# A change to a kernel

A Trainium2 kernel in raw Bass. Each change is traced through the code before it is run; then its result is given, and at the end why.

## The inputs

From the reference program:

~~~python
kernel_name = 'mk_decoder_preln_d4_seqx_r8_1f1ff6'
~~~

The reference program's inputs, by name, type and shape:

~~~text
x: float32 [8, 256, 128]
ctx_1024: float32 [8, 512, 128]
mask_BxSxS2_ik1: int32 [8, 256, 512]
mask_SxS2_ik0: int32 [256, 512]
L0_attn_wq: float32 [128, 1024]
L0_attn_wk_down: float32 [128, 64]
L0_attn_wv_down: float32 [128, 64]
L0_attn_wk_up: float32 [32, 128]
L0_attn_wv_up: float32 [32, 128]
L0_attn_wo: float32 [1024, 128]
L0_xattn_w_q: float32 [128, 128]
L0_xattn_w_k: float32 [128, 128]
L0_xattn_w_v: float32 [128, 128]
L0_xattn_w_o: float32 [128, 128]
L0_ffn_gate_w: float32 [16, 128]
L0_ffn_w1: float32 [16, 128, 512]
L0_ffn_w2: float32 [16, 512, 128]
L1_attn_Wq: float32 [8, 128, 16]
L1_attn_bq: float32 [8, 16]
L1_attn_Wk: float32 [8, 128, 16]
L1_attn_bk: float32 [8, 16]
L1_attn_Wv: float32 [8, 128, 16]
L1_attn_bv: float32 [8, 16]
L1_attn_Wc2q: float32 [8, 16, 8]
L1_attn_bc2q: float32 [8, 8]
L1_attn_Wo: float32 [128, 128]
L1_attn_bo: float32 [128]
L1_attn_g1: float32 [128]
L1_attn_beta1: float32 [128]
L1_attn_g2: float32 [128]
L1_attn_beta2: float32 [128]
L1_attn_W1: float32 [128, 512]
L1_attn_b1: float32 [512]
L1_attn_Wm: float32 [512, 8]
L1_attn_bm: float32 [8]
L1_attn_Wqo: float32 [8, 512]
L1_attn_bqo: float32 [512]
L1_attn_W2: float32 [512, 128]
L1_attn_b2: float32 [128]
L1_xattn_Wq: float32 [128, 128]
L1_xattn_bq: float32 [128]
L1_xattn_Wk: float32 [128, 128]
L1_xattn_bk: float32 [128]
L1_xattn_Wv: float32 [128, 128]
L1_xattn_bv: float32 [128]
L1_xattn_Wo: float32 [128, 128]
L1_xattn_bo: float32 [128]
L1_ffn_gate_query: float32 [16, 128]
L1_ffn_log_temp: float32 []
L1_ffn_w1: float32 [16, 128, 512]
L1_ffn_b1: float32 [16, 512]
L1_ffn_w2: float32 [16, 512, 128]
L1_ffn_b2: float32 [16, 128]
L2_attn_Wq: float32 [128, 1024]
L2_attn_Wkv: float32 [128, 512]
L2_attn_Wo: float32 [1024, 128]
L2_attn_bo: float32 [128]
L2_xattn_Wq: float32 [128, 128]
L2_xattn_bq: float32 [128]
L2_xattn_Wk: float32 [128, 128]
L2_xattn_bk: float32 [128]
L2_xattn_Wv: float32 [128, 128]
L2_xattn_bv: float32 [128]
L2_ffn_gate_w: float32 [8, 128]
L2_ffn_expert_gate: float32 [8, 352, 128]
L2_ffn_expert_up: float32 [8, 352, 128]
L2_ffn_expert_down: float32 [8, 128, 352]
L2_ffn_shared_gate: float32 [352, 128]
L2_ffn_shared_up: float32 [352, 128]
L2_ffn_shared_down: float32 [128, 352]
L3_attn_Wa: float32 [3072, 128]
L3_attn_Wout_w: float32 [128, 1024]
L3_attn_Wout_b: float32 [128]
L3_xattn_Wq: float32 [128, 128]
L3_xattn_bq: float32 [128]
L3_xattn_Wk: float32 [128, 128]
L3_xattn_bk: float32 [128]
L3_xattn_Wv: float32 [128, 128]
L3_xattn_bv: float32 [128]
L3_xattn_Wo: float32 [128, 128]
L3_xattn_bo: float32 [128]
L3_ffn_router_w: float32 [32, 128]
L3_ffn_router_b: float32 [32]
L3_ffn_weights1: float32 [32, 128, 32]
L3_ffn_bias1: float32 [32, 32]
L3_ffn_weights2: float32 [32, 32, 128]
L3_ffn_bias2: float32 [32, 128]
~~~

## The kernel

This version passes the check below. Parts that the changes do not touch are left out, as marked.

~~~python
import concourse.bass as bass
from concourse import mybir
from concourse.alu_op_type import AluOpType as ALU
from contextlib import ExitStack
import struct
import numpy as np
F32 = mybir.dt.float32
BF16 = mybir.dt.bfloat16
I32 = mybir.dt.int32
U32 = mybir.dt.uint32
ACT = mybir.ActivationFunctionType
AX = mybir.AxisListType.X
P = 128
B = 8
S = 256
QT = S // P
NT = B * QT
KX = 512
EPS = 1e-5
# ... lines 20 to 26 stand in the diff
MASKED = -1e30
KEPT_A = 3968
KEPT_X = 1800
class Step:
    def __init__(self, sem, per_pass):
        self.sem, self.per_pass = sem, per_pass
# ... lines 33 to 38 left out
        self.sem, self.per_batch = sem, per_batch
def wait_tally(eng, tally, b, k):
    if b * tally.per_batch + k > 0:
        eng.wait_ge(tally.sem, b * tally.per_batch + k)
# ... lines 43 to 70 left out
        self.sem = ctx.enter_context(nc.semaphore(name + "_weights_ahead"))
# ... lines 72 to 87 left out
def plan_cross(a, cfg):
# ... lines 89 to 93 left out
    a.take("w_o", [1, P])
# ... lines 95 to 100 left out
def plan_rows(a, cfg):
    nkc, heads, kd = cfg["kchunks"], cfg["chunks"] * P // cfg["kd"], cfg["kd"]
    if cfg.get("latent"):
        a.take("q_turned", [heads, P])
        a.take("k_up", [kd])
        a.take("v_up", [kd])
        a.take("o_heads", [heads, P])
# ... lines 108 to 122 left out
def plan_fidelity(a, cfg):
# ... lines 124 to 132 left out
    a.take("w_o", [2, P])
    for n, shape in (("rows", [4, P]), ("w_1t", [4, P]), ("w_qot", [4, P]), ("w_2", [4, P]), ("b_2", [P])):
        a.take("tail_" + n, shape, loaded=False)
def attention_cross(nc, x_sb, const, w, cfg, ahead):
    H, HD, KT = 16, 8, KX // P
    qk_bias, out_bias, masked = cfg.get("qk_bias"), cfg.get("out_bias"), cfg.get("masked")
    scale = cfg["scale"]
    GH = 4
    GROUPS = H // GH
    HALF = H // 2
    T_BANKS, S_SLOTS = 3, 2
# ... lines 144 to 163 stand in the diff
        both.append(("t", (u, 0), off))
        both += places.get((s, 1), [])
        both.append(("t", (u, 1), off))
# ... lines 167 to 175 stand in the diff
    with ExitStack() as ctx:
        sb = lambda n, s, d=F32: ctx.enter_context(nc.sbuf_tensor(cfg["name"] + n, s, d))
        ps = lambda n, s, d=F32: ctx.enter_context(nc.psum_tensor(cfg["name"] + n, s, d))
        sem = Semaphores(nc, ctx, cfg["name"])
        w_q, w_k, w_v, w_o = (ahead.tiles[n] for n in ("w_q", "w_k", "w_v", "w_o"))
# ... lines 181 to 193 left out
        xn = sb("xn", [P, QT, P])
        xT = sb("xT", [P, S])
        whole = {"q": sb("q_whole", [P, S]), "k": sb("k_whole", [P, KX])}
        rest = {"q": sb("q_rest", [P, S]), "k": sb("k_rest", [P, KX])}
# ... lines 198 to 204 stand in the diff
        v = sb("v", [P, 2, KT, H, 32])
        mx = sb("mx", [P, QT, H])
        mrest = sb("mrest", [P, QT, H])
        mparts = sb("mparts", [P, QT, 8, H], BF16)
        m_rows = sb("m_rows", [P, 2, S], BF16)
# ... lines 210 to 213 left out
        headsT = sb("headsT", [P, S])
        ps_s = ps("ps_s", [P, S_SLOTS, 2, BANK])
        ps_t = ps("ps_t", [P, T_BANKS, BANK])
        ps_o = ps("ps_o", [P, 2, S])
        tally = lambda n, per_batch: Tally(sem(n), per_batch)
        cleared, filled, two_made = sem("cleared"), sem("filled"), sem("two_made")
        mask_loaded, mask_made = sem("mask_loaded"), sem("mask_made")
# ... lines 221 to 237 stand in the diff
            wait_tally(eng, full[o[0]], o[2], place_in(o[0], o[1]) + 1)
        def wait_out(eng, o):
            wait_tally(eng, out[o[0]], o[2], place_in(o[0], o[1]) + 1)
        def t_bank(o):
            return ps_t[:, t_place[o] % T_BANKS, :]
        def s_bank(o):
            return ps_s[:, s_place[o] % S_SLOTS]
        def outputs(g):
            return ps_o[:, g % 2, :]
        def split(eng, name, steps, b):
# ... lines 248 to 256 left out
        with nc.Block() as block:
            @block.sync
            def _(sp):
# ... lines 260 to 264 left out
                for kind, k, b in order:
                    par = b % 2
                    if kind == "ln" and b >= 2:
                        wait_out(sp, ("v", 0, b - 2))
                        sp.dma_start(sources[:, par, :], w["ctxT"][b]).then_inc(src_loaded.sem, 16)
                    if kind == "split":
                        wait_tally(sp, q_split, b, 4)
                        sp.dma_start(q_dram[0:3].rearrange("i p k -> p i k"), parts["q"][:]).then_inc(q_stored.sem, 16)
                        sp.dma_start(q_dram[3:5].rearrange("i p k -> p i k"), parts["q"][:, 0:2, :]).then_inc(q_stored.sem, 16)
                        wait_tally(sp, k_split, b, 4)
                        sp.dma_start(k_dram[:].rearrange("i p k -> p i k"), parts["k"][:]).then_inc(k_stored.sem, 16)
# ... lines 276 to 284 stand in the diff
                            wait_tally(sp, full["t"], b - 2, 2 * QUARTER * (k + 1))
                        elif k == 0:
                            sp.wait_ge(filled, 2 * (b + 1))
                        wait_tally(sp, q_stored, b, 32)
                        for a in range(3):
                            sp.dma_start(q_stack[24 * a:24 * a + 24, par, heads],
                                         q_dram[a:a + 3].rearrange("i (d h) k -> (i d) h k", h=H)[:, heads]
                                         ).then_inc(stacked[k].sem, 16)
                        wait_tally(sp, k_stored, b, 16)
                        for a in range(3):
                            sp.dma_start(k_stack[24 * a:24 * a + 24, par, heads],
                                         k_dram[:].rearrange("i (d h) k -> (i d) h k", h=H)[:, heads]
                                         ).then_inc(stacked[k].sem, 16)
            @block.gpsimd
            def _(pool):
                pool.memset(two_ones[:], ONE_PAIR).then_inc(two_made, 1)
                pool.memset(mparts[:], 0.0).then_inc(cleared, 1)
                for kind, k, b in order:
                    if kind == "ln":
# ... lines 304 to 309 left out
                    if kind == "x" and out_bias:
                        wait_tally(pool, ln_done, b + 1, 0)
                        rows = x_sb[:, b * QT:(b + 1) * QT, :]
                        pool.tensor_tensor(rows, rows, b_o[:].rearrange("p (a k) -> p a k", a=1).broadcast_to([P, QT, P]),
                                           ALU.add).then_inc(biased.sem, 1)
                    if kind == "split":
                        for quarter in stacked:
                            wait_tally(pool, quarter, b, 0)
                        if b > 0:
                            wait_out(pool, ("q", 0, b))
                            split(pool, "q", q_split, b)
                        wait_out(pool, ("k", 0, b))
                        split(pool, "k", k_split, b)
            @block.vector
            def _(dve):
                for o in order:
                    kind, k, b = o
                    par = b % 2
                    if kind == "ln":
# ... lines 329 to 336 left out
                    if kind == "ln_rest":
                        wait_tally(dve, ln_pool, b, 1)
                        wait_tally(dve, full["x"], b, 0)
# ... lines 340 to 342 left out
                    if kind == "split" and b == 0:
                        wait_out(dve, ("q", 0, b))
                        split(dve, "q", q_split, b)
# ... lines 346 to 353 left out
                    if kind == "s":
# ... lines 355 to 357 left out
                        if masked:
                            for t in range(QT):
                                span = s_bank(o)[:, t, :]
                                last = dve.tensor_tensor_reduce(span, span, mask_q[:, t, :], 1.0, 2 * MASKED, ALU.add, ALU.max,
                                                                accum_out=mx[:, t, k:k + 1])
                        else:
                            last = dve.tensor_reduce(mx[:, :, k], s_bank(o), AX, ALU.max)
                        last.then_inc(out["s"].sem, 1)
                    if kind == "negate":
                        hs = slice(HALF * k, HALF * (k + 1))
                        wait_tally(dve, out["s"], b, HALF * (k + 1))
                        if k == 0:
                            wait_tally(dve, full["m"], b, 0)
                        else:
                            wait_tally(dve, full["m"], b, 1)
                        dve.tensor_scalar(mparts[:, :, 0, hs], mx[:, :, hs], -1.0, None, ALU.mult).then_inc(m_steps.sem, 1)
                        wait_tally(dve, m_steps, b, 4 * k + 1)
                        dve.scalar_tensor_tensor(mparts[:, :, 1, hs], mx[:, :, hs], -1.0, mparts[:, :, 0, hs], ALU.mult,
                                                 ALU.subtract).then_inc(m_steps.sem, 1)
                        dve.scalar_tensor_tensor(mrest[:, :, hs], mx[:, :, hs], -1.0, mparts[:, :, 0, hs], ALU.mult,
# ... lines 378 to 387 stand in the diff
                            wait_tally(dve, pv_done, b - 1, 0)
                        for t in range(KT):
                            last = dve.tensor_tensor(v[:, par, t, :, 0:HD],
                                                     s_bank(o)[:, 0, t * P:(t + 1) * P].rearrange("p (h d) -> p h d", h=H),
                                                     b_v[:].rearrange("p (h d) -> p h d", h=H), ALU.add)
                        last.then_inc(out["v"].sem, 1)
                    if kind == "norm":
                        wait_full(dve, o)
                        blocks = s_bank(o).rearrange("p t (h c) -> p t h c", c=32)
                        dve.reciprocal(inverse[:], blocks[:, :, :, HD]).then_inc(inverted.sem, 1)
                        wait_tally(dve, inverted, b, 1)
                        wait_tally(dve, full["turned"], b, 0)
                        for t in range(QT):
                            last = dve.tensor_tensor(heads_out[:, t], blocks[:, t, :, 0:HD],
# ... lines 402 to 413 stand in the diff
                    lower = slice(P // 2, P)
                    for stack, words in ((q_stack, const["zero"]), (k_stack, two_ones)):
                        dst = stack[lower, par].rearrange("p h k -> p (h k)").bitcast(F32)
                        act.activation(dst, words[lower, 0:1].broadcast_to(list(dst.shape)), ACT.Copy).then_inc(filled, 1)
                act.wait_ge(two_made, 1)
                fill_stacks(0)
                for o in order:
                    kind, k, b = o
                    par = b % 2
                    if kind == "split" and b == 0:
                        fill_stacks(1)
                    if kind == "x":
                        wait_full(act, o)
                        act.activation(xT[:], t_bank(o)[:, 0:S], ACT.Copy).then_inc(out["x"].sem, 1)
                    if kind == "q":
# ... lines 429 to 432 left out
                        if qk_bias:
                            act.activation(whole["q"][:], t_bank(o)[:, 0:S], ACT.Identity, bias=b_q[:]).then_inc(out["q"].sem, 1)
                        else:
                            act.activation(whole["q"][:], t_bank(o)[:, 0:S], ACT.Copy).then_inc(out["q"].sem, 1)
                    if kind == "k":
                        wait_full(act, o)
                        wait_tally(act, k_split, b, 0)
                        if qk_bias:
                            act.activation(whole["k"][:], t_bank(o), ACT.Identity, bias=b_k[:]).then_inc(out["k"].sem, 1)
                        else:
                            act.activation(whole["k"][:], t_bank(o), ACT.Copy).then_inc(out["k"].sem, 1)
                    if kind == "v" and not qk_bias:
# ... lines 445 to 449 left out
                        act.activation(v[:, par, :, :, 0:HD], s_bank(o)[:, 0, :].rearrange("p (t h d) -> p t h d", t=KT, h=H),
                                       ACT.Copy).then_inc(out["v"].sem, 1)
                    if kind == "t":
                        u, j = k
                        wait_full(act, o)
                        read = H * b + u - RING
# ... lines 456 to 461 stand in the diff
                            wait_tally(act, full["norm"], b, 0)
# ... lines 463 to 469 stand in the diff
                for o in order:
                    kind, k, b = o
                    par = b % 2
                    if o in t_place and t_place[o] >= T_BANKS:
                        wait_out(pe, t_users[t_place[o] - T_BANKS])
                    if o in s_place and s_place[o] >= S_SLOTS:
                        wait_out(pe, s_users[s_place[o] - S_SLOTS])
                    if kind == "x":
                        if b == 0:
                            keep_clock(pe, const, t_bank(o), 10)
                        wait_tally(pe, ln_done, b + 1, 0)
                        for t in range(QT):
                            last = pe.transpose(t_bank(o)[:, t * P:(t + 1) * P], xn[:, t, :], const["ident"][:])
                        last.then_inc(full["x"].sem, 1)
                    if kind == "q":
# ... lines 485 to 487 left out
                        pe.matmul(t_bank(o)[:, 0:S], w_q, xT[:], start=True, stop=True).then_inc(full["q"].sem, 1)
                    if kind == "k":
                        if b >= 2:
                            wait_tally(pe, src_loaded, b - 2, 16)
                        pe.matmul(t_bank(o), w_k, sources[:, par, :], start=True, stop=True).then_inc(full["k"].sem, 1)
                    if kind == "v":
                        for t in range(KT):
                            last = pe.matmul(s_bank(o)[:, 0, t * P:(t + 1) * P], sources[:, par, t * P:(t + 1) * P], w_v, start=True, stop=True)
                        last.then_inc(full["v"].sem, 1)
                    if kind == "s":
                        if b == 0 and k == 0:
                            pe.wait_ge(cleared, 2)
                            keep_clock(pe, const, s_bank(o)[:, 0, :], 24)
                        if k % QUARTER == 0:
                            wait_tally(pe, stacked[k // QUARTER], b, 6 * 16)
                        for t in range(QT):
                            last = pe.matmul(s_bank(o)[:, t, :], q_stack[0:MAX_ROW, par, k, t * P:(t + 1) * P], k_stack[0:MAX_ROW, par, k, :],
                                             start=True, stop=True)
                        last.then_inc(full["s"].sem, 1)
# ... lines 507 to 513 stand in the diff
                        u, j = k
                        if j == 0 and u % HALF == 0:
                            if masked and b == 0 and u == 0:
                                pe.wait_ge(mask_made, 2)
                            wait_tally(pe, m_stacked[u // HALF], b, 16)
                        for t in (0, 1):
                            dst, kt = t_bank(o)[:, t * S:(t + 1) * S], 2 * j + t
                            last = pe.matmul(dst, k_stack[:, par, u, kt * P:(kt + 1) * P], q_stack[:, par, u, :], start=True, stop=not masked)
                            if masked:
                                last = pe.matmul(dst, const["ident_bf"][:], mask_k[:, kt, :], start=False, stop=True)
                        last.then_inc(full["t"].sem, 1)
                    if kind in ("values_first", "values_second"):
                        if kind == "values_first":
# ... lines 527 to 534 stand in the diff
                                h = GH * k + j
                                last = pe.matmul(outputs(k)[32 * j:32 * j + 32, :], v[:, par, t, h, :], p_ring[:, h % RING, t * S:(t + 1) * S],
                                                 start=(t == 0), stop=(t == KT - 1), skip_group_check=True)
                        if kind == "values_second":
                            last.then_inc(pv_done.sem, 1)
                    if kind == "norm":
                        wait_tally(pe, o_done, b, GROUPS)
                        for t in range(QT):
                            for g in range(GROUPS):
                                last = pe.transpose(s_bank(o)[:, t, g * P:(g + 1) * P], oT[:, g, t * P:(t + 1) * P], const["ident"][:])
                        last.then_inc(full["norm"].sem, 1)
                    if kind == "turned":
                        wait_out(pe, ("norm", 0, b))
                        for t in range(QT):
# ... lines 549 to 561 stand in the diff
    R = P // kd
    RS = cfg.get("group", R)
    GROUPS = R // RS
    U = C * GROUPS
    causal, rope, latent, out_bias = cfg.get("causal"), cfg.get("rope"), cfg.get("latent"), cfg.get("out_bias")
# ... lines 567 to 569 left out
    G = B * C
# ... lines 571 to 577 left out
    order = []
    def put(kind, b, k=0):
        if 0 <= b < B:
            order.append((kind, b, k))
    if latent:
        order.append(("absorb", 0, 0))
    for u in range(-2 * U, B * U + 2 * U + 1):
        b, part = divmod(u, U)
        first, second = cfg["slots"][part]
        ends = lambda i: i % GROUPS == GROUPS - 1
        put("scores", b, part)
        put("max", b, part)
        for kind, k, off in first:
            put(kind, b + off, k)
# ... lines 592 to 596 left out
        if ends(u - 1):
            put("inverse", *divmod((u - 1) // GROUPS, C))
        for kind, k, off in second:
            put(kind, b + off, k)
        if ends(u - 2):
            for kind in ("spread", "values", "outputs"):
                put(kind, *divmod((u - 2) // GROUPS, C))
    consumer = {"x": "act", "spread": "act", "y": "dve", "q": cfg["q_to"], "k": cfg["k_to"], "v": cfg["v_to"]}
    items = [o for o in order if o[0] in consumer]
# ... lines 606 to 616 left out
    with ExitStack() as ctx:
        sb = lambda n, s, d=F32: ctx.enter_context(nc.sbuf_tensor(name + n, s, d))
        ps = lambda n, s, d=F32: ctx.enter_context(nc.psum_tensor(name + n, s, d))
        sem = Semaphores(nc, ctx, name)
# ... lines 621 to 623 left out
        w_o = sb("w_o", [P, C, P])
# ... lines 625 to 659 left out
        inverted, widened = sem("inverted"), sem("widened")
        turn_full = sem("turn_full")
        copied = {"act": sem("act_copied"), "dve": sem("dve_copied")}
        pv_full, o_done, x_done = sem("pv_full"), sem("o_done"), sem("x_done")
# ... lines 664 to 693 left out
        with nc.Block() as block:
            @block.sync
            def _(sp):
                if ahead.own:
                    ahead.load(sp)
                if not latent:
                    sp.dma_start(w_o[:], w["w_o"]).then_inc(w_o_in, 16)
# ... lines 701 to 703 left out
            def _(pool):
                if out_bias:
                    ahead.loaded(pool)
                for o in order:
                    kind, b, k = o
                    if kind == "ln":
# ... lines 710 to 716 left out
                    if kind == "inverse":
                        g = b * C + k
                        pool.wait_ge(inverted, g + 1)
# ... lines 720 to 731 left out
            def _(dve):
                if rope:
                    ahead.loaded(dve)
                for o in order:
                    kind, b, k = o
                    g = b * C + k
                    if kind == "absorb":
                        dve.wait_ge(absorbed, 2)
                        dve.tensor_copy(w_o[:].rearrange("p c k -> p (c k)"), ps_s[:, 1, 0:C * P]).then_inc(absorb_out, 1)
                    if kind == "ln":
# ... lines 742 to 749 left out
                    if kind == "ln_rest":
# ... lines 751 to 791 left out
                    if kind == "inverse":
                        dve.wait_ge(exp_done, (g + 1) * R)
                        dve.reciprocal(inverse[:, g % SUM_RING], sums[:, g % SUM_RING]).then_inc(inverted, 1)
                    if kind == "outputs":
                        dve.wait_ge(pv_full, g + 1)
                        wait_taken(dve, ("spread", b, k))
                        dve.tensor_tensor(oT[:, b % 2, k, :], ps_o[:, 0:S], spread[:, g % 2, :], ALU.mult).then_inc(o_done, 1)
# ... lines 799 to 805 left out
            def _(act):
                for o in order:
                    kind, b, k = o
                    g = b * C + k
                    if kind == "absorb":
                        act.wait_ge(absorbed, 1)
                        act.activation(w_q[:], ps_s[:, 0, 0:C * P], ACT.Copy, scale=-cfg["scale"]).then_inc(absorb_out, 1)
                    if kind == "x":
                        wait_item(act, o)
                        act.activation(xT[:], item_bank(o)[:, 0:S], ACT.Copy).then_inc(took["act"], 1)
                    if kind in ("q", "k", "v") and consumer[kind] == "act":
                        dst, src, took_it = projected(act, o)
                        act.activation(dst, src, ACT.Copy, scale=cfg["q_scale"] if kind == "q" else 1.0).then_inc(took_it, 1)
# ... lines 819 to 828 left out
                    if kind == "turn":
                        for n, c, j, slot in heads_of(b, k):
                            if copy_engine(n) == "act":
# ... lines 832 to 834 left out
                                act.activation(probsT[:, n % T_RING, 0:used], ps_p[:, n % 2, 0:used], ACT.Copy).then_inc(copied["act"], 1)
                    if kind == "spread":
                        wait_item(act, o)
                        if g >= 2:
                            act.wait_ge(o_done, g - 1)
                        act.activation(spread[:, g % 2, :], item_bank(o)[:, 0:S], ACT.Copy).then_inc(took["act"], 1)
            @block.tensor
            def _(pe):
                ahead.loaded(pe)
                for o in order:
# ... lines 845 to 880 left out
                    if kind == "scores":
# ... lines 882 to 892 left out
                        for t in range(QT):
                            for n, c, j, slot in heads_of(b, k):
                                rows = slice(kd * j, kd * (j + 1))
                                last = pe.matmul(ps_s[:, n % s_banks, S * t:S * t + keys_of(t)], qT[rows, par, c, t * P:(t + 1) * P],
# ... lines 897 to 913 left out
                    if kind == "values":
# ... lines 915 to 918 left out
                        if g >= 1:
                            pe.wait_ge(o_done, g)
# ... lines 921 to 927 left out
                    if kind == "y":
                        pe.wait_ge(o_done, (b + 1) * C)
# ... lines 930 to 935 left out
def attention_masked(nc, x_sb, const, w, name, ahead):
# ... lines 937 to 941 left out
    order = []
    def put(kind, b, k=0):
        if 0 <= b < B:
            order.append((kind, b, k))
# ... lines 946 to 963 left out
    with ExitStack() as ctx:
        sb = lambda n, s, d=F32: ctx.enter_context(nc.sbuf_tensor(name + n, s, d))
        ps = lambda n, s, d=F32: ctx.enter_context(nc.psum_tensor(name + n, s, d))
        sem = Semaphores(nc, ctx, name)
# ... lines 968 to 990 left out
        copied, inverted, pv_full, x_done = sem("copied"), sem("inverted"), sem("pv_full"), sem("x_done")
# ... lines 992 to 997 left out
        with nc.Block() as block:
# ... lines 999 to 1023 left out
            def _(dve):
                for o in order:
# ... lines 1026 to 1060 left out
                    if kind == "values":
                        dve.wait_ge(exp_done, u + 1)
                        dve.reciprocal(inverse[:, par, k:k + 1], sums[:, par, k:k + 1]).then_inc(inverted, 1)
                        dve.wait_ge(pv_full, u + 1)
                        dve.wait_ge(inverted, u + 1)
                        rows = x_sb[:, b * QT + k, :]
# ... lines 1067 to 1069 left out
            def _(act):
                for o in order:
                    kind, b, k = o
                    u, par = b * QT + k, b % 2
                    if kind == "x":
                        wait_item(act, o)
                        act.activation(xT[:], ps_m[:, 0:S], ACT.Copy).then_inc(took["act"], 1)
# ... lines 1077 to 1094 left out
                    if kind == "turn":
# ... lines 1096 to 1098 left out
                        act.activation(probsT[:, u % 3, :], ps_p[:, u % 2, :], ACT.Copy).then_inc(copied, 1)
# ... lines 1100 to 1153 left out
    for _ in range(times):
        pe.matmul(bank, const["ones_bf"][:], wide, start=True, stop=True)
def normalize_all(nc, x_sb, xn, xT, const, name, to_dram=(), stored=None, loads=()):
    with ExitStack() as ctx:
        sb = lambda n, s, d=F32: ctx.enter_context(nc.sbuf_tensor(name + n, s, d))
        sem = Semaphores(nc, ctx, name)
# ... lines 1160 to 1165 left out
        turned, copied = sem("turned"), sem("copied")
        with nc.Block() as block:
# ... lines 1168 to 1191 left out
            def _(act):
                for c in range(4 if xT is not None else 0):
                    act.wait_ge(turned, 4 * (c + 1))
                    act.activation(xT[:, c * BANK:(c + 1) * BANK], ps_x[:, c, :], ACT.Copy).then_inc(copied, 1)
# ... lines 1196 to 1205 left out
def ffn_argmax_experts(nc, x_sb, const, w, cfg):
# ... lines 1207 to 1211 left out
    LN_PART, H_RING, LAG = NT // 2, 4, 2
    HALF = NT // 2
    BARRED = 1e30
    with ExitStack() as ctx:
        sb = lambda n, s, d=F32: ctx.enter_context(nc.sbuf_tensor(cfg["name"] + n, s, d))
        sem = Semaphores(nc, ctx, cfg["name"])
# ... lines 1218 to 1241 left out
        y_out, t_full, x_done, stored = sem("y_out"), sem("t_full"), sem("x_done"), sem("stored")
# ... lines 1243 to 1247 left out
        t_bank = ps[:, 7, :]
        logit_bank = lambda half: ps[:, 4 + 2 * half, 0:HALF * E].rearrange("p (t e) -> p t e", t=HALF)
        with nc.Block() as block:
# ... lines 1251 to 1270 left out
            def _(dve):
# ... lines 1272 to 1316 left out
                for blk in range(NB):
                    dve.wait_ge(t_full, blk + 1)
                    tiles = slice(blk * TB, (blk + 1) * TB)
                    dve.tensor_tensor(x_sb[:, tiles, :], x_sb[:, tiles, :], t_bank.rearrange("p (t d) -> p t d", t=TB), ALU.add).then_inc(
                        x_done, 1)
            @block.scalar
            def _(act):
                for c in range(NB):
                    act.wait_ge(x_turned, TB * (c + 1))
                    act.activation(xT[:, c * BANK:(c + 1) * BANK], ps[:, c, :], ACT.Copy).then_inc(x_copied, 1)
                def chosen(blk):
                    act.wait_ge(oh_full, blk + 1)
                    act.activation(ohT[:, blk * BANK:(blk + 1) * BANK], oh_bank(blk), ACT.Copy).then_inc(oh_out, 1)
# ... lines 1330 to 1332 left out
                for m in range(N):
# ... lines 1334 to 1341 left out
                    if done >= 0 and m - LAG - 2 == done * CH + CH - 1:
# ... lines 1343 to 1345 left out
                        act.activation(yT[:, done % 2, :], y_bank(done), ACT.Relu).then_inc(y_out, 1)
                act.wait_ge(h_read, N)
                act.wait_ge(t_full, NB - 2)
                act.activation(yT[:, (NB - 1) % 2, :], y_bank(NB - 1), ACT.Relu).then_inc(y_out, 1)
            @block.tensor
            def _(pe):
# ... lines 1352 to 1356 left out
                def turn_choice(blk):
                    pe.wait_ge(route, ROUTE * (blk * TB // HALF + 1))
# ... lines 1359 to 1372 left out
                def down(m):
                    blk, c = divmod(m, CH)
                    if c == 0:
                        if blk >= 2:
                            pe.wait_ge(y_out, blk - 1)
# ... lines 1378 to 1381 left out
                def turn_back(blk):
                    pe.wait_ge(y_out, blk + 1)
# ... lines 1384 to 1418 left out
def ffn_routed_experts(nc, x_sb, const, w, cfg, follow):
# ... lines 1420 to 1422 left out
    TILE = 2 * P
# ... lines 1424 to 1428 left out
    W_RING, Y_RING, H_RING, LN_PART, PART, LOAD_PART = 4, 4, 4, NT // 2, 4, 6
    LOADS = -(-SPARE // LOAD_PART)
    tables = const["tile_tables"]
    with ExitStack() as ctx:
        sb = lambda n, s, d=F32: ctx.enter_context(nc.sbuf_tensor(cfg["name"] + n, s, d))
        sem = Semaphores(nc, ctx, cfg["name"])
# ... lines 1435 to 1475 left out
        h_full, gate_out, h_out, y_full, y_out = (sem(n) for n in ("h_full", "gate_out", "h_out", "y_full", "y_out"))
# ... lines 1477 to 1485 left out
        t_bank = lambda n: ps[:, 4 + n % 2, 0:TILE]
        y_bank = lambda n: ps[:, 6 + n % 2, 0:2 * P]
        with nc.Block() as block:
# ... lines 1489 to 1511 left out
            def _(pool):
# ... lines 1513 to 1534 left out
                for s in range(SPARE):
                    pool.wait_ge(homes, 3 * (s // LOAD_PART + 1))
                    pool.wait_ge(y_out, FIRST + s + 1)
# ... lines 1538 to 1541 left out
                    if s + W_RING < SPARE:
                        pool.wait_ge(y_full, FIRST + s + 1)
                        fetch_weights(s + W_RING)
            @block.vector
            def _(dve):
# ... lines 1547 to 1627 left out
                def products(n):
                    for i, (c0, rows) in enumerate(parts):
                        m = HC * n + i
                        dve.wait_ge(gate_out, m + 1)
                        if i == 0 and n >= 2:
                            dve.wait_ge(y_full, n - 1)
                        dve.tensor_tensor(hid[0:rows, n % 2, i, :], gated[0:rows, m % H_RING, :], h_bank(m)[0:rows, TILE:2 * TILE],
                                          ALU.mult).then_inc(h_out, 1)
                def result(n):
                    dve.wait_ge(y_full, n + 1)
                    full = y_bank(n).rearrange("p (a d) -> p a d", a=2)
                    if n < FIRST:
                        dve.tensor_tensor(x_sb[:, 2 * n:2 * n + 2, :], x_sb[:, 2 * n:2 * n + 2, :], full, ALU.add).then_inc(y_out, 1)
# ... lines 1641 to 1644 left out
                    dve.tensor_copy(y[:, s % Y_RING], full).then_inc(y_out, 1)
# ... lines 1646 to 1662 left out
                dve.wait_ge(y_out, FIRST)
# ... lines 1664 to 1672 left out
            def _(act):
                for c in range(NT // 4):
                    act.wait_ge(x_turned, 4 * (c + 1))
                    act.activation(xT[:, c * BANK:(c + 1) * BANK], ps[:, c, :], ACT.Copy).then_inc(x_copied, 1)
                act.wait_ge(route, 2)
                act.activation(prob[:], logits[:], ACT.Exp).then_inc(exped, 1)
                for c in range(NT // 4):
                    part = slice(4 * c, 4 * c + 4)
                    act.activation(xn[:, 1, part, 0:P], xn[:, 0, part, 0:P], ACT.Copy).then_inc(doubled, 1)
                def gates(n):
                    for i, (c0, rows) in enumerate(parts):
# ... lines 1684 to 1687 left out
                        act.activation(gated[0:rows, m % H_RING, :], h_bank(m)[0:rows, 0:TILE], ACT.Silu).then_inc(gate_out, 1)
                def turned_copy(n):
# ... lines 1690 to 1692 left out
                    act.activation(slotsT[:, n % 2, :], t_bank(n), ACT.Copy).then_inc(rows_out, 1)
# ... lines 1694 to 1701 left out
            def _(pe):
# ... lines 1703 to 1744 left out
                def down(n):
                    wt = weights_of(n)
                    pe.wait_ge(h_out, HC * (n + 1))
                    if n >= 2:
                        pe.wait_ge(y_out, n - 1)
# ... lines 1750 to 1753 left out
                    last.then_inc(y_full, 1)
# ... lines 1755 to 1778 left out
def ffn_capacity_experts(nc, x_sb, const, w, cfg, follow):
    E, HID = 16, 512
    CAP = int(1.25 * NT * P / E)
    HC = HID // P
    PLACES = E * CAP
    HALF = CAP // 2
    PART, Y_RING, LN_PART = 4, 4, NT // 2
    PT = PLACES // P
    with ExitStack() as ctx:
        sb = lambda n, s, d=F32: ctx.enter_context(nc.sbuf_tensor(cfg["name"] + n, s, d))
        sem = Semaphores(nc, ctx, cfg["name"])
# ... lines 1790 to 1822 left out
        h_full, h_out, y_full, y_out = sem("h_full"), sem("h_out"), sem("y_full"), sem("y_out")
# ... lines 1824 to 1828 left out
        t_bank = lambda e: ps[:, 1 + e % 2, 0:CAP]
        h_bank = lambda e, k: ps[:, 4 + 2 * (e % 2) + k, 0:2 * CAP]
        y_bank = lambda e: ps[0:HALF, 3 * (e % 2), 0:2 * P]
        with nc.Block() as block:
# ... lines 1833 to 1851 left out
            def _(pool):
# ... lines 1853 to 1864 left out
                for e in range(E):
                    pool.wait_ge(homes, 3 * (e // PART + 1))
                    pool.wait_ge(y_out, e + 1)
# ... lines 1868 to 1872 left out
            def _(dve):
# ... lines 1874 to 1924 left out
                def turned_copy(e):
# ... lines 1926 to 1928 left out
                    dve.tensor_copy(slotsT[:, e % 2, :], t_bank(e)).then_inc(rows_out, 1)
# ... lines 1930 to 1940 left out
                for e in range(E):
# ... lines 1942 to 1945 left out
                    dve.wait_ge(y_full, e + 1)
                    if e >= Y_RING:
                        dve.wait_ge(y_stored[e % Y_RING], 32 * (e // Y_RING))
                    dve.tensor_copy(y[:, e % Y_RING], y_bank(e).rearrange("p (a d) -> p a d", a=2)).then_inc(y_out, 1)
# ... lines 1950 to 1955 left out
            def _(act):
                for c in range(NT // 4):
                    act.wait_ge(x_turned, 4 * (c + 1))
                    act.activation(xT[:, c * BANK:(c + 1) * BANK], ps[:, 4 + c, :], ACT.Copy).then_inc(x_copied, 1)
# ... lines 1960 to 1962 left out
                for n in range(E // PART):
                    act.dma_start(slots[:, 2 * PART * n:2 * PART * (n + 1), :],
                                  slot_dram[n * PART * CAP:(n + 1) * PART * CAP].rearrange("(t p) d -> p t d", p=HALF)).then_inc(
                                      slots_in[n], 16)
                for e in range(E):
                    if e >= 2:
                        act.wait_ge(y_full, e - 1)
# ... lines 1970 to 1974 left out
            def _(pe):
# ... lines 1976 to 2017 left out
                def back_to_model(e):
                    pe.wait_ge(h_out, 2 * e + 2)
                    if e >= 2:
                        pe.wait_ge(y_out, e - 1)
# ... lines 2022 to 2036 left out
def ffn_choosing_experts(nc, x_sb, const, w, cfg, follow):
    E, HID, CAP, ROUNDS = 16, 512, int(S * 2.0 / 16), 6
# ... lines 2039 to 2041 left out
    J = B // BQ
    ROWS = J * P
    with ExitStack() as ctx:
        sb = lambda n, s, d=F32: ctx.enter_context(nc.sbuf_tensor(cfg["name"] + n, s, d))
        sem = Semaphores(nc, ctx, cfg["name"])
# ... lines 2047 to 2074 left out
        rows = sb("rows", [P, E * J, P])
# ... lines 2076 to 2089 left out
        h_full, h_out, y_full, y_out = sem("h_full"), sem("h_out"), sem("y_full"), sem("y_out")
        even_back, odd_back, summed = sem("even_back"), sem("odd_back"), sem("summed")
        t_bank = lambda e: ps[:, 1 + e % 2, 0:ROWS]
# ... lines 2093 to 2286 left out
def attention_fidelity(nc, x_sb, y_all, const, w, name, tail_loads, tail_loaded, ahead, follow):
    H, HD, NQ = 8, 16, 8
    PAIRS, GROUPS, RING3 = H // 2, 2, 3
    HALF, TILT, SIN_PART, EPS_COS = 0.5, 0.1, 10.0, 1e-8
# ... lines 2291 to 2298 left out
    order = []
    def put(kind, b, k=0):
        if 0 <= b < B:
            order.append((kind, b, k))
# ... lines 2303 to 2361 left out
    with ExitStack() as ctx:
        sb = lambda n, s, d=F32: ctx.enter_context(nc.sbuf_tensor(name + n, s, d))
        ps = lambda n, s, d=F32: ctx.enter_context(nc.psum_tensor(name + n, s, d))
        sem = Semaphores(nc, ctx, name)
        w_q, w_k, w_v, w_c, w_o = (ahead.tiles[n] for n in ("w_q", "w_k", "w_v", "w_c", "w_o"))
# ... lines 2367 to 2408 left out
        inverted, widened, pv_full, o_done, y_out = sem("inverted"), sem("widened"), sem("pv_full"), sem("o_done"), sem("y_out")
# ... lines 2410 to 2426 left out
        with nc.Block() as block:
# ... lines 2428 to 2503 left out
            def _(dve):
# ... lines 2505 to 2507 left out
                for o in order:
# ... lines 2509 to 2554 left out
                    if kind == "fid":
# ... lines 2556 to 2559 left out
                        for a in range(2):
# ... lines 2561 to 2564 left out
                            for t in range(QT):
                                split = lambda ap: ap.rearrange("p (t k) -> p t k", t=QT)
# ... lines 2567 to 2606 left out
                    if kind == "y":
                        wait_item(dve, o)
                        dve.wait_ge(based, b + 1)
                        rows = y_all[:, b * QT:(b + 1) * QT, :]
# ... lines 2611 to 2667 left out
            def _(pe):
# ... lines 2669 to 2671 left out
                for o in order:
# ... lines 2673 to 2732 left out
                    if kind in ("cw", "dots"):
# ... lines 2734 to 2739 left out
                        for t in range(QT):
                            for a in range(2):
                                j = 2 * (k % 2) + a
                                rows = slice(32 * j, 32 * j + 32)
# ... lines 2744 to 2788 left out
    sem = Semaphores(nc, ctx, name)
# ... lines 2790 to 2796 left out
def fidelity_tail(nc, x_sb, y_all, const, t, name):
# ... lines 2798 to 2801 left out
    with ExitStack() as ctx:
        sb = lambda n, s: ctx.enter_context(nc.sbuf_tensor(name + n, s, F32))
        ps = lambda n, s: ctx.enter_context(nc.psum_tensor(name + n, s, F32))
        sem = t["semaphores"]
# ... lines 2806 to 2824 left out
        with nc.Block() as block:
# ... lines 2826 to 2832 left out
                pool.wait_ge(t["sem"], LOADED)
# ... lines 2834 to 2913 left out
                act.wait_ge(t["sem"], LOADED)
# ... lines 2915 to 2929 left out
            def _(pe):
                pe.wait_ge(t["sem"], LOADED)
# ... lines 2932 to 2961 left out
                for i in range(NB):
                    for a in range(TB):
                        rows = slice(32 * a, 32 * a + 32)
# ... lines 2965 to 2967 left out
def attention_fidelity_layer(nc, x_sb, const, w, cfg, ahead, follow):
    name = cfg["name"]
    with ExitStack() as ctx:
        y_all = ctx.enter_context(nc.sbuf_tensor(name + "y_all", [P, NT, P], F32))
# ... lines 2972 to 2978 left out
        sem = Semaphores(nc, own, "start_")
# ... lines 2980 to 2996 left out
def decoder(nc, x, out, const_in, layers):
    experts = {"L0f": ffn_capacity_experts, "L1f": ffn_choosing_experts, "L2f": ffn_routed_experts, "L3f": ffn_argmax_experts}
    with ExitStack() as ctx:
        x_sb = ctx.enter_context(nc.sbuf_tensor("x_sb", [P, NT, P], F32))
# ... lines 3001 to 3037 left out
        with nc.semaphore("stored") as stored, nc.Block() as block:
# ... lines 3039 to 3092 left out
def layouts(I):
# ... lines 3094 to 3109 left out
    order=[h for p in pairs for h in p]
# ... lines 3111 to 3166 left out
ROWS={
# ... lines 3168 to 3179 left out
def kernel(**inputs):
# ... lines 3181 to 3184 left out
    def dram(name, a):
        arrays[name] = np.ascontiguousarray(a)
        return nc.dram_tensor(name, arrays[name].shape, mybir.dt.from_np(arrays[name].dtype), kind="ExternalInput").ap()
# ... lines 3188 to 3199 left out
~~~

## The check

Each version is built for the chip and then run in the instruction-level simulator with its race detector on. The run must end, and the outputs must be finite and agree with the reference within bounds. A version can fail by a data race, a semaphore race, a deadlock, NaN or inf, wrong values, a read of memory that it has not written, or a refusal by the build. The simulator fills memory that was never written with NaN and refuses most reads of bytes that still belong to an earlier tile.

## Change 1, to the kernel above

~~~diff
--- before.py
+++ after.py
@@ -20,7 +20,7 @@
 QUARTER = 4
 MAX_ROW = P - 3
 ONE_PAIR = struct.unpack("<f", struct.pack("<I", 0x3f803f80))[0]
-LAG = 12
+LAG = 13
 RING = 8
 BANK = 512
 MASKED_FINITE = -1e9
@@ -144,20 +144,19 @@
     places = {}
     def put(kind, k, time, phase):
         places.setdefault((time % H, phase), []).append((kind, k, 1 - time // H))
-    for kind, k, time, phase in (("ln", 0, -15, 1), ("ln_rest", 0, -15, 3), ("x", 0, -14, 3), ("q", 0, -12, 2), ("k", 0, -11, 2),
-                                 ("split", 0, -11, 3), ("stack", 0, -5, 3), ("stack", 1, -4, 3), ("stack", 2, -3, 3),
-                                 ("stack", 3, -2, 3), ("v", 0, 3, 3), ("negate", 0, 7, 3), ("m", 0, 9, 3),
+    for kind, k, time, phase in (("ln", 0, -19, 1), ("ln_rest", 0, -18, 1), ("x", 0, -16, 3), ("q", 0, -14, 2), ("k", 0, -13, 2),
+                                 ("split", 0, -13, 3), ("stack", 0, -7, 3), ("stack", 1, -6, 3), ("stack", 2, -5, 3),
+                                 ("stack", 3, -3, 3), ("v", 0, 3, 3), ("negate", 0, 7, 3), ("m", 0, 9, 3),
                                  ("negate", 1, 15, 3), ("m", 1, 17, 3)):
         put(kind, k, time, phase)
     for g in range(GROUPS):
         ends = LAG + GH * g + GH - 1
-        put("values_first", g, ends + (1 if g == 2 else 2), 3)
-        put("values_second", g, ends + (2 if g == 2 else 3), 2)
-        put("outputs", g, ends + (3 if g == 2 else 4), 1)
+        put("values_first", g, ends + 2, 3)
+        put("values_second", g, ends + 3, 2)
+        put("outputs", g, ends + 4, 1)
     put("norm", 0, LAG + 22, 2)
-    put("turned", 0, LAG + 24, 2)
-    put("project", 0, LAG + 25, 2)
-    put("add", 0, LAG + 25, 3)
+    put("turned", 0, LAG + 25, 1)
+    put("y", 0, LAG + 26, 2)
     both = []
     for s in range(H):
         u, off = (s - LAG) % H, 1 if s >= LAG else 0
@@ -167,9 +166,9 @@
         both += places.get((s, 2), [])
         both.append(("s", s, 1))
         both += places.get((s, 3), [])
-    order = [(kind, k, seq + off) for seq in range(-2, B + 2) for kind, k, off in both if 0 <= seq + off < B]
-    t_users = [o for o in order if o[0] in ("t", "x", "q", "k", "turned")]
-    s_users = [o for o in order if o[0] in ("s", "m", "v", "norm")]
+    order = [(kind, k, seq + off) for seq in range(-3, B + 3) for kind, k, off in both if 0 <= seq + off < B]
+    t_users = [o for o in order if o[0] in ("t", "x", "q", "k", "m", "turned")]
+    s_users = [o for o in order if o[0] in ("s", "v", "norm", "y")]
     t_place = {o: n for n, o in enumerate(t_users)}
     s_place = {o: n for n, o in enumerate(s_users)}
     assert len(order) == len(set(order))
@@ -198,7 +197,6 @@
         parts = {"q": sb("q_parts", [P, 3, S], BF16), "k": sb("k_parts", [P, 3, KX], BF16)}
         q_dram = nc.dram_tensor(cfg["name"] + "q_dram", [5, P, S], BF16)
         k_dram = nc.dram_tensor(cfg["name"] + "k_dram", [3, P, KX], BF16)
-        m_dram = nc.dram_tensor(cfg["name"] + "m_dram", [2, 3, H, S], BF16)
         two_ones = sb("two_ones", [P, 1])
         q_stack = sb("q_stack", [P, 2, H, S], BF16)
         k_stack = sb("k_stack", [P, 2, H, KX], BF16)
@@ -221,17 +219,16 @@
         src_loaded = tally("src_loaded", 16)
         ln_done, ln_pool, biased = tally("ln_done", 3 * QT + 1), tally("ln_pool", 1), tally("biased", 1)
         full = {n: tally(n + "_full", c) for n, c in (("x", 1), ("q", 1), ("k", 1), ("v", 1), ("s", H), ("m", 2), ("t", 2 * H),
-                                                     ("norm", 1), ("turned", 1))}
+                                                     ("norm", 1), ("turned", 1), ("y", 1))}
         out = {n: tally(n + "_out", c) for n, c in (("x", 1), ("q", 1), ("k", 1), ("v", 1), ("s", H), ("m", 2), ("t", 2 * H),
-                                                   ("norm", 1), ("turned", 1))}
+                                                   ("norm", 1), ("turned", 1), ("y", 1))}
         q_split, k_split = tally("q_split", 4), tally("k_split", 4)
         q_stored, k_stored = tally("q_stored", 32), tally("k_stored", 16)
-        m_stored = [tally(f"m_stored_{j}_", 16) for j in range(2)]
-        m_stacked = [tally(f"m_stacked_{j}_", 16) for j in range(2)]
+        m_stacked = [tally(f"m_stacked_{j}_", 3 * 16) for j in range(2)]
         stacked = [tally(f"stacked_{j}_", 6 * 16) for j in range(H // QUARTER)]
         m_steps = tally("m_steps", 8)
         pv_done, o_done = tally("pv_done", GROUPS), tally("o_done", GROUPS)
-        inverted, y_full, y_out = tally("inverted", 1), tally("y_full", 1), tally("y_out", 1)
+        inverted = tally("inverted", 1)
         def place_in(kind, k):
             return 2 * k[0] + k[1] if kind == "t" else (k if kind in ("s", "m") else 0)
         def wait_full(eng, o):
@@ -276,9 +273,9 @@
                     if kind == "m":
                         heads = slice(HALF * k, HALF * (k + 1))
                         wait_out(sp, ("m", k, b))
-                        sp.dma_start(m_dram[k].rearrange("i h k -> (i h) k"), m_rows[0:3 * H, k]).then_inc(m_stored[k].sem, 16)
-                        wait_tally(sp, m_stored[k], b, 16)
-                        sp.dma_start(q_stack[MAX_ROW:MAX_ROW + 3, par, heads], m_dram[k][:, heads]).then_inc(m_stacked[k].sem, 16)
+                        for i in range(3):
+                            sp.dma_start(q_stack[MAX_ROW + i:MAX_ROW + i + 1, par, heads],
+                                         m_rows[H * i + HALF * k:H * i + HALF * (k + 1), k]).then_inc(m_stacked[k].sem, 16)
                     if kind == "stack":
                         heads = slice(QUARTER * k, QUARTER * (k + 1))
                         if b >= 2:
@@ -378,10 +375,6 @@
                                                  ALU.subtract).then_inc(m_steps.sem, 1)
                         wait_tally(dve, m_steps, b, 4 * k + 3)
                         dve.tensor_tensor(mparts[:, :, 2, hs], mrest[:, :, hs], mparts[:, :, 1, hs], ALU.subtract).then_inc(m_steps.sem, 1)
-                    if kind == "m":
-                        wait_full(dve, o)
-                        wait_tally(dve, m_stored[k], b, 0)
-                        dve.tensor_copy(m_rows[:, k], s_bank(o)[:, 0, :].bitcast(BF16)[:, 0:S]).then_inc(out["m"].sem, 1)
                     if kind == "v" and qk_bias:
                         wait_full(dve, o)
                         if b >= 2:
@@ -402,12 +395,12 @@
                                                      inverse[:, t, :].rearrange("p (h c) -> p h c", c=1).broadcast_to([P, H, HD]),
                                                      ALU.mult)
                         last.then_inc(out["norm"].sem, 1)
-                    if kind == "add":
-                        wait_tally(dve, y_full, b, 1)
+                    if kind == "y":
+                        wait_full(dve, o)
                         if out_bias:
                             wait_tally(dve, biased, b, 1)
                         rows = x_sb[:, b * QT:(b + 1) * QT, :]
-                        dve.tensor_tensor(rows, rows, outputs(1).rearrange("p (t k) -> p t k", t=QT), ALU.add).then_inc(y_out.sem, 1)
+                        dve.tensor_tensor(rows, rows, s_bank(o)[:, 0, 0:S].rearrange("p (t k) -> p t k", t=QT), ALU.add).then_inc(out["y"].sem, 1)
             @block.scalar
             def _(act):
                 def fill_stacks(par):
@@ -456,6 +449,10 @@
                         if read >= 0 and j == 0 and u % GH == 0:
                             wait_tally(act, pv_done, 0, read // GH + 1)
                         act.activation(p_ring[:, u % RING, j * BANK:(j + 1) * BANK], t_bank(o), ACT.Exp, scale=scale).then_inc(out["t"].sem, 1)
+                    if kind == "m":
+                        wait_full(act, o)
+                        wait_tally(act, m_stacked[k], b, 0)
+                        act.activation(m_rows[:, k], t_bank(o).bitcast(BF16)[:, 0:S], ACT.Copy).then_inc(out["m"].sem, 1)
                     if kind == "outputs":
                         wait_tally(act, pv_done, b, k + 1)
                         if k == 0:
@@ -463,7 +460,7 @@
                         act.activation(oT[:, k, :], outputs(k), ACT.Copy).then_inc(o_done.sem, 1)
                     if kind == "turned":
                         wait_full(act, o)
-                        wait_tally(act, y_full, b, 0)
+                        wait_tally(act, full["y"], b, 0)
                         act.activation(headsT[:], t_bank(o)[:, 0:S], ACT.Copy).then_inc(out["turned"].sem, 1)
             @block.tensor
             def _(pe):
@@ -507,7 +504,7 @@
                     if kind == "m":
                         wait_tally(pe, m_steps, b, 4 * (k + 1))
                         for t in range(QT):
-                            last = pe.transpose(s_bank(o)[:, 0, :].bitcast(BF16)[:, t * P:(t + 1) * P],
+                            last = pe.transpose(t_bank(o).bitcast(BF16)[:, t * P:(t + 1) * P],
                                                 mparts[:, t, :, :].rearrange("p a h -> p (a h)"), const["ident_bf"][:])
                         last.then_inc(full["m"].sem, 1)
                     if kind == "t":
@@ -527,8 +524,6 @@
                             wait_tally(pe, out["t"], b, 2 * GH * (k + 1))
                             if k == 0:
                                 wait_out(pe, ("v", 0, b))
-                            if k == 1:
-                                wait_tally(pe, y_out, b, 0)
                             wait_tally(pe, o_done, b, k)
                         for t in ((0, 1) if kind == "values_first" else (2, 3)):
                             for j in range(GH):
@@ -549,13 +544,11 @@
                             last = pe.transpose(t_bank(o)[:, t * P:(t + 1) * P], heads_out[:, t].rearrange("p h d -> p (h d)"),
                                                 const["ident"][:])
                         last.then_inc(full["turned"].sem, 1)
-                    if kind == "project":
+                    if kind == "y":
                         wait_out(pe, ("turned", 0, b))
-                        if b < B - 1:
-                            wait_tally(pe, o_done, b + 1, 1)
                         for t in range(QT):
-                            last = pe.matmul(outputs(1)[:, t * P:(t + 1) * P], headsT[:, t * P:(t + 1) * P], w_o[:, 0, :], start=True, stop=True)
-                        last.then_inc(y_full.sem, 1)
+                            last = pe.matmul(s_bank(o)[:, 0, t * P:(t + 1) * P], headsT[:, t * P:(t + 1) * P], w_o[:, 0, :], start=True, stop=True)
+                        last.then_inc(full["y"].sem, 1)
         sem.clear()
 def attention_rows(nc, x_sb, const, w, cfg, ahead, follow):
     C, kd = cfg["chunks"], cfg["kd"]
~~~

### Trace

1. Diff in order.
   - `LAG` goes 12 to 13, and `places` gets new times. `project` and `add` become one kind, `y`.
   - `order` runs over `range(-3, B + 3)`. `m` moves from `s_users` to `t_users`, and `y` joins `s_users`.
   - `m_dram` is removed.
   - `full`/`out` gain `y`. `m_stored`, `y_full` and `y_out` go. `m_stacked` becomes `3 * 16` per batch.
   - SP `m`: three direct SBUF to SBUF DMAs, `m_rows` to `q_stack` rows 125, 126, 127.
   - The evacuation of `m` moves from DVE to ACT, from `t_bank`.
   - DVE `y` reads `s_bank(o)[:, 0, 0:S]`, ACT `turned` waits on `full["y"]`, PE `m` writes `t_bank`, PE `y` writes `s_bank`.
   - PE `values_first` loses its `y_out` wait.

2. Range of `order`. `ln` at -19 has offset 1 - (-2) = 3, so b = 0 appears at seq = -3, the first trip. `y` at 13 + 26 = 39 has offset -1, so b = 7 appears at seq = 8, and the range reaches 10. `t` has u = s - 13 with offset 1 for s = 13..15, else u = s + 3 with offset 0. Head u therefore runs at time 13 + u. Nothing is dropped.

3. Could an engine wait on something later in `order`?
   - Values: group k needs heads to 4k + 3 (time 16 + 4k) and runs at 18 + 4k. The second half is at 19 + 4k phase 2, outputs at 20 + 4k phase 1. `wait_tally(pe, o_done, b, k)` needs outputs k-1 at 16 + 4k. This is earlier.
   - `p_ring`: head 8 at time 21 needs group 0 (19). Head 0 of the next batch at 29 needs group 2 (27). Head 4 at 33 needs group 3 (31). All are earlier.
   - Outputs 0 of batch b at 20 phase 1 waits for the `norm` of b-1, at 35 - 16 = 19 phase 2. This is earlier, by one slot.
   - Stack 3 of b at -3 phase 3 waits for the last head of b-2, at 28 - 32 = -4. This is earlier.
   - `turned` at 38 follows `norm` at 35, and `y` at 39 follows `turned`.
   No cycle appears.

4. PSUM rings. Each `t` user (t, x, q, k, m, turned) is emptied by ACT with its own `out` increment, and PE waits for `t_users[t_place[o] - T_BANKS]`. For `m`, `place_in` gives k, so the wait is 2b + k + 1, matching ACT's `out["m"]` increments. In the `s` ring, `y` is emptied by DVE with `out["y"]`, and PE waits two places back. Bank reuse is ordered. The removed `y_out` wait guarded `outputs(1)`, which `y` no longer uses. The `o_done` wait still orders the two halves of `ps_o`.

5. New operands. ACT reads bf16 from PSUM, and the Trainium skill's PSUM page allows ScalarE reads at element alignment. Its output is bf16 in SBUF, so the narrow PSUM write rule does not apply. The PE transposes fill bf16 columns 0:128 and 128:256, even runs on aligned words. The `y` matmuls write 2 x 128 fp32 columns of one bank, each complete with `start=True, stop=True`. `headsT` is rewritten only after `full["y"]` of the earlier batch.

6. The DMA operands. For i = 1, k = 1 the destination is `q_stack[126:127, par, 8:16]`, [1, 8, 256], and the source is `m_rows[24:32, 1]`, [8, 256]. Both hold 2048 bf16 elements. Is the extra unit dimension refused? No printed line or skill statement settles that, so a small build risk remains. The rows are right: `mparts` flattens as `p (a h)`, so part i of head h lies at partition 16i + h. The source partitions stand in dim 0, and the destination lies in one partition.

7. Reuse of `m_rows` and `q_stack`. ACT `m` does `wait_tally(act, m_stacked[k], b, 0)`, which is 48b: all three DMAs of every earlier batch. That protects `m_rows`. The bottom rows of `q_stack` are filled before SP passes `sp.wait_ge(filled, 2 * (b + 1))`. For b >= 2 the stack steps 0 and 1 wait for heads 0..7 of b-2 before `m` 0, and steps 2 and 3 for the rest before `m` 1. These writes are ordered after the old reads.

8. Who tells PE that the new rows are in? The producer is `.then_inc(m_stacked[k].sem, 16)` on each of three DMAs, so for b = 0 the semaphore rises to 48. The consumer, outside every hunk, still reads `wait_tally(pe, m_stacked[u // HALF], b, 16)`. With `per_batch` now 48 the numbers are:
   - b = 0: wait for 16, while the full count is 48.
   - b = 1: wait for 64, while the full count is 96.
   - b = 7: wait for 352, while the full count is 384.
   At each batch PE may continue after a third of the increments.

9. Does something else make PE wait for all 48? The ACT wait at 48b covers older batches only, and it comes with the next `m` of the same k, at time 25 for k = 0, after head 0 at 13. The other PE waits before a `t` matmul are bank waits on ACT. No SP wait follows the three DMAs before head 0. So nothing closes it.

10. What does the 16 prove? All three DMAs come from SP without a wait between them. The Trainium skill's DMA page says completion is not FIFO per issuing engine. It also says that DMAs in flight sharing a semaphore can fill each other's count, early engine increments included. So the wait for 16 can be met by the first, second or third DMA, or by a mixture. That is a wait that different increments can meet.

11. The consequence in data: the `t` matmul reads `q_stack[:, par, u, :]` on all 128 partitions, rows 125..127 included. Rows 126 and 127 may still be in flight. The same fault is thus also an unordered access, first at batch 0, head 0. If increments were taken in issue order, the wait would prove row 125 alone and the failure would show as a data race instead.

12. Remaining waits: `negate` guards `mparts` with `full["m"]`, and `values_first` waits for `v`, as before. `biased` still precedes the DVE `y` addition. No second ordering fault is found.

13. Weighing: step 8 is certain on every schedule, since the count of 16 stands against 48. The ambiguous wait is met on PE before the matmul that reads the rows, so a semaphore race ranks first, with the data race on `q_stack` rows 125..127 close behind. The shape question of step 6 is a minor build risk. The forecast is failure on the `m_stacked` wait.

Verdict before the run: it fails with a semaphore race (chance of passing: 4 in 100).

### Result

The version failed with a semaphore race.

~~~text
SemaphoreRace: PE (I-4253) waits for semaphore $166 L0x_m_stacked_0_ >= 16, which can be met by SP (I-2299) (incremented it to 16) and also by SP (I-2301) (incremented it to 48): on hardware the wait may pass after either.
~~~

## Trying a fix

Step 8 found it, with steps 10 and 11: `wait_tally(pe, m_stacked[u // HALF], b, 16)` is PE's wait for 16 on `L0x_m_stacked_0_`. The message's increments to 16 by I-2299 and to 48 by I-2301 are SP's row DMAs; PE must wait for all 48.

~~~diff
--- before.py
+++ after.py
@@ -513,5 +513,5 @@
                             if masked and b == 0 and u == 0:
                                 pe.wait_ge(mask_made, 2)
-                            wait_tally(pe, m_stacked[u // HALF], b, 16)
+                            wait_tally(pe, m_stacked[u // HALF], b, 3 * 16)
                         for t in (0, 1):
                             dst, kt = t_bank(o)[:, t * S:(t + 1) * S], 2 * j + t
~~~

PE now waits for 48(b + 1), which only all three DMAs of the batch can complete, so rows 125 to 127 have landed before head 0 or head 8. The next batch's increments follow ACT's wait for the full earlier count, so they cannot stand in. The total reaches 384 after batch 7, so no deadlock follows. The remaining risk is a second fault behind the first, in the moved banks or a left-out wait; it weighs little. Chance of passing: 90 in 100.

The patched version passed the check.

The patched version passed, so the build takes the three DMAs and no fault showed behind the first in the simulator; it was not run on a chip. The patch cures the fault: PE waits for the whole count of the batch. No more order is added than the `t` matmuls need, since they read all three rows, and the direct DMAs, the timetable and the moved banks all stay.

## Why change 1 failed

A wait on a shared semaphore proves that a given DMA has landed only when its count cannot be reached without all of that DMA's increments. This rule comes from the message and agrees with the Trainium skill's DMA page, on which step 10 rests. Before the change one DMA per batch and k gave 16, the full count. A chip would be exposed too: some of rows 125 to 127 may not have landed (not run).

The trace in hindsight. The forecast was right. Step 8 decided it, setting the wait of 16 against a full count of 48; steps 9 and 10 showed that no other wait closes it and that several increments can meet it. Recounted, 64 against 96 at batch 1 and 352 against 384 at batch 7 hold. Two sentences of step 9 are too broad. SP does wait after the three DMAs and before head 0: the next batch's stack steps 1 and 2, at times 10 and 11 of this batch, wait on `q_stored` and `k_stored`, among others. PE has one more wait before a `t` matmul, `pe.wait_ge(mask_made, 2)`, when the kernel is masked. None of these waits concerns `m_stacked`, so the conclusion of step 9 holds. The patched version keeps the three DMAs and their shapes, which settles the build doubt of step 6 and, for the simulator only, the timetable and bank reuse of steps 2 to 4. The "data race instead" of step 11 was conditional; the message shows the semaphore race. The possible data race rests on the same wait, and the patched version does not have it.

To carry over. When one DMA is split into several on the same semaphore, recompute every wait on that semaphore, including consumers outside the diff, and check that none can pass before every DMA whose data it guards has landed. For DMAs in flight together, as here, that takes the full sum of their increments on top of the earlier count; a smaller count is enough only where the increments that it leaves out are ordered after the wait or after those that it counts.
